# A change to a kernel

A Trainium2 kernel in Tile for eight cores. Each change is traced through the code before it is run; then its result is given, and at the end why.

## The inputs

From the reference program:

~~~python
kernel_name = 'mk_metaformer_d1_conv_nchw256_007682'
~~~

The reference program's inputs, by name, type and shape, before any split over the cores:

~~~text
x: bfloat16 [4, 256, 64, 64]
L0_conv_weight: bfloat16 [256, 256, 3, 3]
L0_conv_bias: bfloat16 [256]
L0_conv_offset_w: bfloat16 [18, 256, 3, 3]
L0_conv_offset_b: bfloat16 [18]
L0_ffn_router_w: bfloat16 [8, 256]
L0_ffn_w1: bfloat16 [8, 256, 256]
L0_ffn_b1: bfloat16 [8, 256]
L0_ffn_w2: bfloat16 [8, 256, 256]
L0_ffn_b2: bfloat16 [8, 256]
~~~

## The kernel

This version passes the check below.

~~~python
import numpy as np
import ml_dtypes
import concourse.bass as bass
import concourse.tile as tile
from concourse import mybir
from contextlib import ExitStack
F32 = mybir.dt.float32
F16 = mybir.dt.float16
BF16 = mybir.dt.bfloat16
U16 = mybir.dt.uint16
U32 = mybir.dt.uint32
I32 = mybir.dt.int32
ALU = mybir.AluOpType
ACTF = mybir.ActivationFunctionType
NT = 4
R = 8
WP = 72
E = 8
REACH = 3.0
SP = (0, 1)
C = 192
PAD = 0
M = 18 * 576
def input_shard_spec():
    return {"x": (("core_a", "core_b"), None, None, None)}
def V(ap, dims, off=0):
    return bass.AP(ap.tensor, ap.offset + off, [list(ap.ap[0])] + [list(d) for d in dims])
class K:
    def __init__(self, tc, ins, outs, es):
        self.tc, self.nc, self.ins, self.out, self.es = tc, tc.nc, ins, outs[0], es
    def constants(self):
        nc = self.nc
        tab = np.zeros((4, 32, 16, 2, 8), np.float32)
        m, r2, p8 = np.arange(16)[:, None, None], np.arange(2)[None, :, None], np.arange(8)[None, None, :]
        for g in range(4):
            for k in range(9):
                tab[g, k] = (2 * g + r2) + k // 3 - 1 - (m - 4) + 0 * p8
                tab[g, 9 + k] = p8 + 8 * (m % 2) - 4 - m // 2 + k % 3 - 1 + 0 * r2
        cen = (np.eye(256, dtype=np.float32) - 1.0 / 256).reshape(2, 128, 256).transpose(1, 0, 2)
        mk = np.zeros((128, 3), np.float32)
        mk[:, 1] = 1.0
        self.tab_d = nc.inline_tensor(tab.reshape(128, 256).astype(np.float16), "tab")
        self.cen_d = nc.inline_tensor(np.ascontiguousarray(cen).reshape(128, 512).astype(ml_dtypes.bfloat16), "cen")
        self.id16_d = nc.inline_tensor(np.eye(128, dtype=np.float16), "id16")
        self.idb_d = nc.inline_tensor(np.eye(128).astype(ml_dtypes.bfloat16), "idb")
        self.iota_d = nc.inline_tensor(np.tile(np.arange(8, dtype=np.float32), (128, 1)), "iota8")
        p, q = np.arange(128)[:, None], np.arange(128)[None, :]
        g16 = np.concatenate([p < q, np.ones((128, 128)), p % 16 == q % 16, np.tile(q % 16, (128, 1)),
                              np.tile(np.arange(96), (128, 1)), 2 * (p // 16 == np.arange(8))], 1)
        self.g16_d = nc.inline_tensor(g16.astype(np.float16), "g16")
        g32 = np.concatenate([2 * (p + 128 * np.arange(4)), np.tile(C * np.arange(8), (128, 1))], 1)
        self.g32_d = nc.inline_tensor(g32.astype(np.float32), "g32")
        i = np.arange(36)
        base = np.stack([8 * (i // 9) + (i % 9) // 3 - 1, i % 3 - 1], 1).reshape(72)
        tok = np.arange(512)
        rc = np.concatenate([tok // 64, tok % 64])
        p = np.arange(128)[:, None]
        src = np.concatenate([2 * np.arange(32)[None, :] + p // 64, p % 64], 1)
        far = np.concatenate([np.tile(base, (128, 1)), np.tile(rc, (128, 1)), src], 1)
        self.far_d = nc.inline_tensor(far.astype(np.float32), "far")
        self.top_d = nc.inline_tensor(np.tile(np.array([[0, 32]], np.float32), (128, 1)), "top")
        self.mask_d = nc.inline_tensor(mk, "hmask")
    def pools(self):
        tc, es = self.tc, self.es
        self.cst = es.enter_context(tc.sbuf_pool(name="cst", bufs=1))
        self.wk = es.enter_context(tc.sbuf_pool(name="wk", bufs=2))
        self.sp = es.enter_context(tc.sbuf_pool(name="sp", bufs=4))
        self.ps = es.enter_context(tc.psum_pool(name="ps", bufs=1))
        self.pacc = es.enter_context(tc.psum_pool(name="pacc", bufs=1))
        self.dr = es.enter_context(tc.tile_pool(name="dr", bufs=1, space=bass.MemoryType.DRAM))
    def loads(self, early):
        nc, ins, cst = self.nc, self.ins, self.cst
        pid = nc.sync.partition_id()
        half = nc.sync.snap(pid % 2)
        x = ins["x"]
        self.xr = xr = cst.tile([128, 2, 40, 64], BF16, name="xr")
        xv = x.rearrange("b (a p) h w -> p (b a) h w", p=128)
        for lo, n in ((0, 12), (12, 20)):
            nc.sync.dma_start(out=V(xr[:], [[2560, 2], [1, n * 64]], (4 + lo) * 64),
                              in_=xv[:, :, bass.ds(half * 32 + lo, n), :].rearrange("p a r w -> p a (r w)"))
        self.hm = cst.tile([128, 2], F32, name="hm")
        nc.sync.dma_start(out=self.hm[:], in_=self.mask_d[:, bass.ds(half, 2)])
        self.top = early.tile([128, 1], F32, name="top")
        nc.sync.dma_start(out=self.top[:], in_=self.top_d[:, bass.ds(half, 1)])
        self.o32 = early.tile([128, NT, 128], F32, name="o32")
        def halo(lo, at, q=nc.scalar):
            q.dma_start(out=V(xr[:], [[2560, 2], [1, 256]], at * 64),
                                in_=xv[:, :, lo:lo + 4, :].rearrange("p a r w -> p a (r w)"))
        halo(28, 0)
        self.cen = early.tile([128, 2, 256], BF16, name="cen")
        nc.scalar.dma_start(out=self.cen[:], in_=self.cen_d[:, :])
        self.idb = cst.tile([128, 128], BF16, name="idb")
        nc.scalar.dma_start(out=self.idb[:], in_=self.idb_d[:, :])
        self.own = early.tile([18, 256, 9], BF16, name="own")
        nc.scalar.dma_start(out=self.own[:], in_=ins["L0_conv_offset_w"].rearrange("o c a b -> o c (a b)"))
        halo(32, 36, nc.gpsimd)
        self.tab = early.tile([128, 16, 2, 8], F16, name="tab")
        nc.gpsimd.dma_start(out=self.tab[:], in_=self.tab_d[:, :])
        self.id16 = cst.tile([128, 128], F16, name="id16")
        nc.gpsimd.dma_start(out=self.id16[:], in_=self.id16_d[:, :])
        self.obn = cst.tile([1, 2, 9], BF16, name="obn")
        nc.gpsimd.dma_start(out=self.obn[:], in_=ins["L0_conv_offset_b"].rearrange("(u k s) -> u s k", s=2, u=1))
        self.wn = early.tile([128, 2, 256, 9], BF16, name="wn")
        wv = ins["L0_conv_weight"].rearrange("(h o) c a b -> o h c (a b)", o=128)
        for a in range(2):
            nc.gpsimd.dma_start(out=self.wn[:, a], in_=wv[:, a])
        self.onw = cst.tile([128, 128], BF16, name="onw")
        nc.vector.memset(self.onw[:], 1.0 / 256)
        self.one = cst.tile([1, 128], BF16, name="one")
        nc.vector.memset(self.one[:], 1.0)
        self.of = early.tile([128, NT, 2, WP], F16, name="of")
        nc.gpsimd.memset(self.of[:], 0.0)
        self.cT = early.tile([128, 16, 2, WP], F16, name="cT")
        for r2 in range(2):
            nc.gpsimd.tensor_copy(V(self.cT[:], [[144, 16], [8, 9], [1, 8]], r2 * WP), V(self.tab[:], [[16, 16], [0, 9], [1, 8]], r2 * 8))
    def late_loads(self):
        nc, ins, cst = self.nc, self.ins, self.cst
        self.rwn = cst.tile([8, 256], BF16, name="rwn")
        nc.gpsimd.dma_start(out=self.rwn[:], in_=ins["L0_ffn_router_w"][:, :])
        self.b1n = cst.tile([8, 256], BF16, name="b1n")
        nc.gpsimd.dma_start(out=self.b1n[:], in_=ins["L0_ffn_b1"][:, :])
        self.b2n = cst.tile([8, 256], BF16, name="b2n")
        nc.gpsimd.dma_start(out=self.b2n[:], in_=ins["L0_ffn_b2"][:, :])
        self.cbn = cst.tile([2, 128], BF16, name="cbn")
        nc.gpsimd.dma_start(out=self.cbn[:], in_=ins["L0_conv_bias"].rearrange("(a p) -> a p", p=128))
        self.g16 = cst.tile([128, 616], F16, name="g16")
        nc.gpsimd.dma_start(out=self.g16[:], in_=self.g16_d[:, :])
        self.g32 = cst.tile([128, 12], F32, name="g32")
        nc.gpsimd.dma_start(out=self.g32[:], in_=self.g32_d[:, :])
        self.iot = cst.tile([128, 8], F32, name="iot")
        nc.gpsimd.dma_start(out=self.iot[:], in_=self.iota_d[:, :])
        self.w1 = cst.tile([128, E, 2, 256], BF16, name="w1")
        nc.gpsimd.dma_start(out=self.w1[:], in_=ins["L0_ffn_w1"].rearrange("e (a p) f -> p e a f", p=128))
        self.w2 = cst.tile([128, E, 2, 256], BF16, name="w2")
        nc.gpsimd.dma_start(out=self.w2[:], in_=ins["L0_ffn_w2"].rearrange("e (a p) f -> p e a f", p=128))
    def small_weights(self):
        nc, cst, ps, idb = self.nc, self.cst, self.ps, self.idb
        self.owT = owT = cst.tile([128, 9, 2, 32], BF16, name="owT")
        nc.vector.memset(owT[:], 0.0)
        self.obT = cst.tile([1, 32], BF16, name="obT")
        nc.vector.memset(self.obT[:], 0.0)
        nc.vector.tensor_copy(self.obT[:, 0:18], self.obn[:].rearrange("u s k -> u (s k)"))
        pm = ps.tile([128, 18, 18], BF16, name="pm", tag="mi")
        for k in range(9):
            for a in range(2):
                nc.tensor.transpose(pm[:, k * 2 + a, :], V(self.own[:], [[9, 128]], (a * 128) * 9 + k), idb[0:18, 0:18])
        for a in range(2):
            nc.vector.tensor_copy(
                V(owT[:], [[64, 9], [9, 2], [1, 9]], a * 32),
                V(pm[:], [[36, 9], [1, 2], [2, 9]], a * 18))
    def other_weights(self):
        nc, cst, ps, idb = self.nc, self.cst, self.ps, self.idb
        self.rwT = cst.tile([128, 2, 8], BF16, name="rwT")
        self.b1T = cst.tile([128, 2, 8], F32, name="b1T")
        self.b2T = cst.tile([128, 2, 8], F32, name="b2T")
        self.cbT = cst.tile([128, 2], F32, name="cbT")
        pm2 = ps.tile([128, 64], BF16, name="pm2", tag="mi")
        for a in range(2):
            nc.tensor.transpose(pm2[:, a * 8:a * 8 + 8], self.rwn[:, a * 128:(a + 1) * 128], idb[0:8, 0:8])
            nc.tensor.transpose(pm2[:, 16 + a * 8:24 + a * 8], self.b1n[:, a * 128:(a + 1) * 128], idb[0:8, 0:8])
        for a in range(2):
            nc.tensor.transpose(pm2[:, 40 + a * 8:48 + a * 8], self.b2n[:, a * 128:(a + 1) * 128], idb[0:8, 0:8])
        nc.vector.tensor_copy(self.b2T[:], V(pm2[:], [[8, 2], [1, 8]], 40))
        nc.tensor.transpose(pm2[:, 32:34], self.cbn[:], idb[0:2, 0:2])
        nc.vector.tensor_copy(self.rwT[:], V(pm2[:], [[8, 2], [1, 8]]))
        nc.vector.tensor_copy(self.b1T[:], V(pm2[:], [[8, 2], [1, 8]], 16))
        nc.vector.tensor_copy(self.cbT[:], pm2[:, 32:34])
    def conv_weight(self, k):
        nc = self.nc
        if k == 0:
            self.wT = self.cst.tile([128, 9, 2, 256], BF16, name="wT")
        pw = self.ps.tile([128, 2, 256], BF16, name="pw", tag="ph")
        for a in range(2):
            for oh in range(2):
                nc.tensor.transpose(pw[:, a, oh * 128:(oh + 1) * 128],
                                    V(self.wn[:], [[9, 128]], oh * 2304 + a * 128 * 9 + k), self.idb[:])
        nc.scalar.copy(self.wT[:, k], pw[:])
    def rstd(self, pool, pvar, n, eps, masks=()):
        nc = self.nc
        v = pool.tile([128, n], F32, name="v")
        nc.vector.tensor_scalar(v[:], pvar[:], eps, None, op0=ALU.add)
        y = pool.tile([128, n], F32, name="y")
        yi = y[:].bitcast(I32)
        nc.vector.tensor_scalar(yi, v[:].bitcast(I32), 1, None, op0=ALU.logical_shift_right)
        nc.vector.tensor_scalar(yi, yi, -1.0, float(0x5F3759DF), op0=ALU.mult, op1=ALU.add)
        q = pool.tile([128, n], F32, name="q")
        for _ in range(2):
            nc.vector.tensor_tensor(q[:], y[:], y[:], op=ALU.mult)
            nc.vector.scalar_tensor_tensor(q[:], q[:], -0.5, v[:], op0=ALU.mult, op1=ALU.mult)
            nc.vector.scalar_tensor_tensor(y[:], q[:], 1.5, y[:], op0=ALU.add, op1=ALU.mult)
        for lo, msk in masks:
            nc.vector.tensor_scalar(y[:, lo:lo + 2], y[:, lo:lo + 2], msk, None, op0=ALU.mult)
        hl = pool.tile([128, 2, n], BF16, name="hl")
        nc.vector.tensor_copy(hl[:, 0], y[:])
        nc.vector.tensor_tensor(hl[:, 1], y[:], hl[:, 0], op=ALU.subtract)
        return hl
    def spread(self, hl, n, g0, tag):
        nc = self.nc
        prs = self.ps.tile([128, 512], F32, name="prs", tag=tag, bufs=2 if tag == "pp" else 1)
        for g in range(4):
            for p in range(2):
                nc.tensor.matmul(prs[:, g * 128:(g + 1) * 128], V(hl[:], [[0, 128]], p * n + g0 + g), self.idb[:],
                                 start=p == 0, stop=p == 1)
        return prs
    def variance(self, pvar, sq, g0):
        for g in range(4):
            for a in range(2):
                self.nc.tensor.matmul(pvar[:, g0 + g:g0 + g + 1], sq[:, a, g * 128:(g + 1) * 128], self.onw[:, 0:1],
                                      start=a == 0, stop=a == 1)
    def norm_begin(self, ms, early):
        nc, xr, n = self.nc, self.xr, 4 * len(ms)
        if ms[0] == 0:
            self.xn = early.tile([128, 2, 40, 64], F16, name="xn")
            self.xb = early.tile([128, 2, 8, 320], F16, name="xb")
            self.xc = {}
        pvar = None
        for i, m in enumerate(ms):
            sq = self.wk.tile([128, 2, 512], BF16, name="sq")
            if m < 2:
                pxc = self.pacc.tile([128, 2, 512], F32, name="pxc", tag="acc" if m == 0 else "py")
                half = lambda oh: pxc[:, oh]
            else:
                xc = early.tile([128, 2, 512], F16, name="xcs", bufs=3)
            for oh in range(2):
                if m >= 2:
                    ph = self.ps.tile([128, 512], F32, name="pxh", tag="pp", bufs=2)
                    half = lambda oh: ph[:]
                for a in range(2):
                    nc.tensor.matmul(half(oh), self.cen[:, a, oh * 128:(oh + 1) * 128],
                                     V(xr[:], [[1, 512]], a * 2560 + m * 512), start=a == 0, stop=a == 1)
                if m >= 2:
                    nc.scalar.copy(xc[:, oh], ph[:])
            self.xc[m] = pxc if m < 2 else xc
            nc.scalar.activation(sq[:], self.xc[m][:], ACTF.Square)
            if pvar is None:
                pvar = self.ps.tile([128, n], F32, name="pvar", tag="mi")
            self.variance(pvar, sq, 4 * i)
        return pvar
    def norm_rstd(self, ms, pvar, early):
        masks = [(0, self.hm[:, 0:1])] if 0 in ms else [(4 * ms.index(4) + 2, self.hm[:, 1:2])] if 4 in ms else []
        return self.rstd(early, pvar, 4 * len(ms), 1e-6, masks)
    def norm_end(self, ms, hl, early):
        nc, xn, xb, n = self.nc, self.xn, self.xb, 4 * len(ms)
        for i, m in enumerate(ms):
            prs = self.spread(hl, n, 4 * i, "mi" if m % 2 == 0 else "ph")
            if m < 2:
                prc = early.tile([128, 512], F32, name="prc", bufs=2)
                nc.scalar.copy(prc[:], prs[:])
                prs = prc
            nc.vector.tensor_tensor(V(xn[:], [[2560, 2], [1, 512]], m * 512), self.xc[m][:], V(prs[:], [[0, 2], [1, 512]]), op=ALU.mult)
        for m in ms:
            for a in range(2):
                nc.gpsimd.tensor_copy(V(xb[:], [[8, 8], [320, 8], [1, 8]], a * 2560 + m * 64),
                                      V(xn[:], [[64, 8], [8, 8], [1, 8]], a * 2560 + m * 512))
    def offsets(self, t):
        nc, xn = self.nc, self.xn
        po = self.ps.tile([128, 2, 64], F32, name="po", tag="mi")
        terms = [(k, a) for k in (4, 1, 7, 0, 2, 3, 5, 6, 8) for a in range(2)]
        for n, (k, a) in enumerate(terms):
            dy, dx = k // 3 - 1, k % 3 - 1
            c0, c1 = max(0, -dx), 64 - max(0, dx)
            for g in range(4):
                r0 = 4 + 8 * t + 2 * g + dy
                nc.tensor.matmul(V(po[32 * g:32 * g + 32], [[64, 2], [1, c1 - c0]], c0), self.owT[:, k, a, :],
                                 xn[:, a, r0:r0 + 2, c0 + dx:c1 + dx], start=n == 0, stop=False, skip_group_check=True)
        for g in range(4):
            nc.tensor.matmul(V(po[32 * g:32 * g + 32], [[1, 128]]), self.obT[:], self.one[:], start=False, stop=True, skip_group_check=True)
        nc.scalar.copy(V(self.of[:], [[WP, 2], [1, 64]], t * 2 * WP + 4), po[:])
        nc.scalar.copy(self.o32[:, t], V(po[:], [[1, 128]]))
    def hats(self, t, early):
        nc = self.nc
        if t == 0:
            self.hd = self.dr.tile([NT, 16, M], F16, name="hd")
        h = early.tile([128, 16, 2 * WP], F16, name="h", bufs=2)
        nc.vector.tensor_tensor(h[:], V(self.of[:], [[0, 16], [1, 2 * WP]], t * 2 * WP), V(self.cT[:], [[2 * WP, 16], [1, 2 * WP]]), op=ALU.add)
        hi = h[:].bitcast(U16)
        nc.vector.tensor_scalar(hi, hi, 0x7FFF, None, op0=ALU.bitwise_and)
        nc.vector.tensor_scalar(h[:], h[:], 1.0, 1.0, op0=ALU.min, op1=ALU.subtract)
        d = self.hd[t]
        for g in range(4):
            q = (nc.sync, nc.scalar)[g % 2] if t == 0 else nc.gpsimd
            q.dma_start(out=bass.AP(d.tensor, d.offset + 2 * g * WP, [[576, 18], [M, 16], [1, 2 * WP]]), in_=h[32 * g:32 * g + 18])
    def reach_flag(self, early):
        nc = self.nc
        ab = early.tile([128, NT * 128], F32, name="ab")
        nc.vector.tensor_scalar(ab[:].bitcast(I32), self.o32[:].rearrange("p t f -> p (t f)").bitcast(I32), 0x7FFFFFFF, None, op0=ALU.bitwise_and)
        mx = early.tile([128, 1], F32, name="mx1")
        nc.vector.reduce_max(mx[:], ab[:], axis=mybir.AxisListType.X)
        gt = early.tile([128, 1], BF16, name="gt")
        nc.vector.tensor_scalar(gt[:], mx[:], REACH, 256.0, op0=ALU.is_gt, op1=ALU.mult)
        pf = self.ps.tile([1, 1], F32, name="pf", tag="mi")
        nc.tensor.matmul(pf[:], gt[:], self.onw[:, 0:1], start=True, stop=True)
        fi = early.tile([1, 1], I32, name="fi")
        nc.vector.scalar_tensor_tensor(fi[:], V(self.S[0:1], [[1, 1]], 4), 0.0, pf[:], op0=ALU.min, op1=ALU.add)
        return fi
    def far_conv(self, flag):
        nc, tc, ps = self.nc, self.tc, self.ps
        xv = self.ins["x"].rearrange("b (a p) h w -> p (b a) (h w)", p=128)
        flag = nc.values_load(flag[0:1, 0:1], min_val=0, max_val=128)
        od = self.dr.tile([NT * 18, 512], F32, name="od")
        with tc.If(flag > 0), tc.sbuf_pool(name="far", bufs=1) as fp:
            far = fp.tile([128, 1129], F32, name="far")
            nc.gpsimd.dma_start(out=far[:], in_=self.far_d[:, :])
            do = od[:]
            for g in range(4):
                for s in range(2):
                    nc.gpsimd.dma_start(out=bass.AP(do.tensor, do.offset + s * 512 + g * 128, [[1024, 9], [18 * 512, NT], [1, 128]]),
                                        in_=self.o32[32 * g + 9 * s:32 * g + 9 * s + 9])
            xT = fp.tile([128, 32, 256], F16, name="fxT")
            vr = fp.tile([128, 32], F32, name="fvr")
            xf = fp.tile([128, 2, 128], BF16, name="xf")
            sq = fp.tile([128, 256], F32, name="fsq")
            with tc.For_i(0, 32, 1) as b:
                nc.gpsimd.dma_start(out=xf[:], in_=xv[:, :, bass.ds(b * 128, 128)])
                px = ps.tile([128, 256], F32, name="px", tag="ph")
                for a in range(2):
                    nc.tensor.matmul(px[:], xf[:, a, :], self.cen[:, a, :], start=a == 0, stop=a == 1)
                nc.scalar.activation(sq[:], px[:], ACTF.Square)
                nc.vector.reduce_sum(vr[:, bass.ds(b, 1)], sq[:], axis=mybir.AxisListType.X)
                nc.vector.tensor_copy(xT[:, bass.ds(b, 1), :].rearrange("p u c -> p (u c)"), px[:])
            nc.vector.tensor_scalar(vr[:], vr[:], 1.0 / 256, None, op0=ALU.mult)
            hl = self.rstd(fp, vr, 32, 1e-6)
            rs = fp.tile([128, 32], F32, name="frs")
            nc.vector.tensor_tensor(rs[:], hl[:, 0], hl[:, 1], op=ALU.add)
            nc.vector.tensor_tensor(xT[:], xT[:], V(rs[:], [[1, 32], [0, 256]]), op=ALU.mult)
            nc.vector.tensor_scalar(far[:, 72:584], far[:, 72:584], self.top[:], None, op0=ALU.add)
            p = fp.tile([128, 2, 512], F32, name="fp")
            h = [fp.tile([128, 512], F32, name=f"fh{i}") for i in range(2)]
            hx = fp.tile([128, 512], F16, name="fhx")
            S = fp.tile([128, 512], F16, name="fS")
            blk = fp.tile([128, 256], F16, name="blk")
            wk = fp.tile([128, 2, 256], BF16, name="fwk")
            smp = fp.tile([128, 2, 512], F16, name="fsmp")
            pa = self.acc
            pw = self.pacc.tile([128, 2, 512], F32, name="pw2", tag="py")
            def hat(dst, pos, src):
                nc.vector.tensor_scalar(h[0][:], pos, src, None, op0=ALU.subtract)
                nc.vector.tensor_scalar(h[1][:].bitcast(I32), h[0][:].bitcast(I32), 0x7FFFFFFF, None, op0=ALU.bitwise_and)
                nc.vector.tensor_scalar(dst, h[1][:], 1.0, 1.0, op0=ALU.min, op1=ALU.subtract)
            def zero(t):
                for a in range(2):
                    nc.vector.memset(t[:, a], 0.0)
            def add(dst, src):
                nc.vector.tensor_copy(h[0][:], src)
                nc.vector.tensor_tensor(dst, dst, h[0][:], op=ALU.add)
            with tc.For_i(0, NT, 1) as t:
                zero(pw)
                with tc.For_i(0, 9, 1) as k:
                    i = t * 9 + k
                    nc.gpsimd.dma_start(out=p[:], in_=od[bass.ds(i * 2, 2), :].rearrange("s f -> (s f)").partition_broadcast(128))
                    for s in range(2):
                        nc.vector.tensor_tensor(p[:, s], p[:, s], far[:, 72 + 512 * s:584 + 512 * s], op=ALU.add)
                        nc.vector.tensor_scalar(p[:, s], p[:, s], far[:, bass.ds(i * 2 + s, 1)], None, op0=ALU.add)
                    hat(hx[:], p[:, 1], far[:, 1128:1129])
                    nc.vector.tensor_copy(wk[:], self.wT[:, bass.ds(k, 1)].rearrange("p u a o -> p (u a) o"))
                    zero(pa)
                    with tc.For_i(0, 32, 1) as b:
                        hat(S[:], p[:, 0], far[:, bass.ds(b + 1096, 1)])
                        nc.vector.tensor_tensor(S[:], S[:], hx[:], op=ALU.mult)
                        nc.vector.tensor_copy(blk[:], xT[:, bass.ds(b, 1), :].rearrange("p u c -> p (u c)"))
                        for a in range(2):
                            pb = ps.tile([128, 512], F32, name="pb", tag="ph")
                            nc.tensor.matmul(pb[:], blk[:, a * 128:(a + 1) * 128], S[:], start=True, stop=True)
                            add(pa[:, a], pb[:])
                    nc.vector.tensor_copy(smp[:], pa[:])
                    for oh in range(2):
                        pb = ps.tile([128, 512], F32, name="pb", tag="ph")
                        for a in range(2):
                            nc.tensor.matmul(pb[:], wk[:, a, oh * 128:(oh + 1) * 128], smp[:, a, :], start=a == 0, stop=a == 1)
                        add(pw[:, oh], pb[:])
                xt = self.xr[:, :, bass.ds(t * 8 + 4, 8), :].rearrange("p a r w -> p a (r w)")
                nc.vector.tensor_tensor(xt, xt, pw[:], op=ALU.add)
            nc.vector.memset(self.wT[:].rearrange("p k a o -> p (k a o)"), 0.0)
            zero(self.acc)
    def blocks(self, t):
        nc = self.nc
        if t == 0:
            self.xT = self.cst.tile([128, NT, 8, 256], F16, name="xT")
        for jj in range(2):
            pt = self.ps.tile([128, 4, 256], F16, name="pt", tag="ph")
            for j4 in range(4):
                for a in range(2):
                    nc.tensor.transpose(pt[:, j4, a * 128:(a + 1) * 128],
                                        self.xb[:, a, jj * 4 + j4, 64 * t:64 * t + 128], self.id16[:])
            nc.any.tensor_copy(self.xT[:, t, jj * 4:jj * 4 + 4, :], pt[:])
    def sample(self, t, k):
        nc, sp = self.nc, self.sp
        groups = (0, 1, 3, 6) if t == 0 else (0, 3, 6)
        if k in groups:
            self.k0 = k
            n = 576 * (([*groups, 9])[groups.index(k) + 1] - k)
            self.xh = self.wk.tile([128, 2, 1728], F16, name="xh")
            self.yh = self.wk.tile([128, 1728], F16, name="yh")
            d = self.hd[t]
            for s in range(2):
                nc.sync.dma_start(out=self.xh[:, s, 0:n], in_=bass.AP(d.tensor, d.offset + s * M + (9 + k) * 576, [[0, 16], [2 * M, 8], [1, n]]))
            nc.sync.dma_start(out=self.yh[:, 0:n], in_=bass.AP(d.tensor, d.offset + k * 576, [[M, 16], [0, 8], [1, n]]))
        o = (k - self.k0) * 576
        S = sp.tile([128, 8, 9, 16], F16, name="S")
        nc.vector.tensor_tensor(V(S[:], [[16, 71], [8, 2], [1, 8]]), V(self.xh[:], [[8, 71], [1736, 2], [1, 8]], o),
                                V(self.yh[:], [[8, 71], [8, 2], [1, 8]], o), op=ALU.mult)
        self.S = S
        smp = sp.tile([128, 2, 512], F16, name="smp")
        for a in range(2):
            pp = self.ps.tile([128, 512], F32, name="pp", tag="pp", bufs=2)
            for n, j in enumerate((0, 2, 4, 6, 1, 3, 5, 7)):
                c0, c1 = max(0, 8 * j - 4), min(64, 8 * j + 12)
                nc.tensor.matmul(V(pp[:], [[64, 8], [1, c1 - c0]], c0), self.xT[:, t, j, a * 128:(a + 1) * 128],
                                 V(S[:], [[144, 8], [1, c1 - c0]], j * 16 + c0 - (8 * j - 4)),
                                 start=n == 0, stop=n == 7, skip_group_check=True)
            nc.scalar.copy(smp[:, a, :], pp[:])
        return smp
    def weigh(self, t, k, smp):
        nc = self.nc
        if k == 0:
            self.acc = self.pacc.tile([128, 2, 512], F32, name="acc", tag="acc")
        for oh in range(2):
            for a in range(2):
                nc.tensor.matmul(self.acc[:, oh, :], self.wT[:, k, a, oh * 128:(oh + 1) * 128], smp[:, a, :],
                                 start=k == 0 and a == 0, stop=k == 8 and a == 1)
    def post(self, t):
        nc, wk, ps, lt = self.nc, self.wk, self.ps, self.late
        acc = self.acc
        tt = lt.tile([128, 2, 512], F32, name="tt", bufs=4)
        tb = lt.tile([128, 2, 512], F16, name="tb")
        for a in range(2):
            nc.vector.scalar_tensor_tensor(tt[:, a, :], acc[:, a, :], self.cbT[:, a:a + 1],
                                           V(self.xr[:], [[1, 512]], a * 2560 + (4 + 8 * t) * 64),
                                           op0=ALU.add, op1=ALU.add)
        nc.vector.tensor_copy(tb[:], tt[:])
        sparse = t in SP
        if sparse:
            xin = lt.tile([128, PAD + 512, 2], F16, name="xin", bufs=2)
            lnw = V(xin[:], [[1, 2], [2, 512]], PAD * 2)
            lnc = lambda a, lo, n: V(xin[:], [[2, n]], (PAD + lo) * 2 + a)
        else:
            ln = lt.tile([128, 2, 512], F16, name="ln", bufs=2)
            lnw = ln[:]
            lnc = lambda a, lo, n: ln[:, a, lo:lo + n]
        pmean = ps.tile([128, 512], F32, name="pmean", tag="mi")
        for a in range(2):
            nc.tensor.matmul(pmean[:], self.onw[:], tb[:, a, :], start=a == 0, stop=a == 1)
        xc = lt.tile([128, 2, 512], F16, name="xc")
        nc.vector.tensor_tensor(xc[:], tt[:], V(pmean[:], [[0, 2], [1, 512]]), op=ALU.subtract)
        sq = wk.tile([128, 2, 512], BF16, name="sq")
        nc.scalar.activation(sq[:], xc[:], ACTF.Square)
        pvar = ps.tile([128, 4], F32, name="pvar", tag="mi")
        self.variance(pvar, sq, 0)
        hl = self.rstd(lt, pvar, 4, 1e-5)
        prs = self.spread(hl, 4, 0, "mi")
        nc.vector.tensor_tensor(lnw, xc[:], V(prs[:], [[0, 2], [1, 512]]), op=ALU.mult)
        nc.gpsimd.tensor_tensor(tt[:], tt[:], lnw, op=ALU.add)
        pl = ps.tile([128, 4, 8], F32, name="pl", tag="mi")
        for g in range(4):
            for a in range(2):
                nc.tensor.matmul(pl[:, g, :], lnc(a, g * 128, 128), self.rwT[:, a, :], start=a == 0, stop=a == 1)
        lg = lt.tile([128, 4, 8], F32, name="lg")
        nc.vector.tensor_copy(lg[:], pl[:])
        mx = lt.tile([128, 4, 8], F32, name="mx")
        mi = lt.tile([128, 4, 8], U32, name="mi")
        for g in range(4):
            nc.vector.max(mx[:, g, :], lg[:, g, :])
            nc.vector.max_index(mi[:, g, :], mx[:, g, :], lg[:, g, :])
        mif = lt.tile([128, 4, 2], F32, name="mif")
        nc.vector.tensor_copy(mif[:], mi[:, :, 0:2])
        dd = lt.tile([128, 4, 2], F32, name="dd")
        nc.vector.tensor_tensor(dd[:, :, 0], mx[:, :, 0], mx[:, :, 1], op=ALU.subtract)
        nc.vector.tensor_tensor(dd[:, :, 1], mx[:, :, 1], mx[:, :, 0], op=ALU.subtract)
        nc.scalar.activation(dd[:], dd[:], ACTF.Tanh, scale=0.5)
        nc.vector.tensor_scalar(dd[:], dd[:], 1.0, 0.5, op0=ALU.add, op1=ALU.mult)
        ws = lt.tile([128, 4], F32, name="ws")
        nc.vector.tensor_tensor(ws[:], dd[:, :, 0], dd[:, :, 1], op=ALU.add)
        nc.vector.tensor_scalar(ws[:], ws[:], 1e-12, None, op0=ALU.max)
        nc.vector.reciprocal(ws[:], ws[:])
        nc.vector.tensor_tensor(dd[:], dd[:], V(ws[:], [[1, 4], [0, 2]]), op=ALU.mult)
        cm = lt.tile([128, 4, 8], BF16, name="cm", bufs=4)
        oh = lt.tile([128, 2, 4, 8], F32, name="oh")
        e0 = lt.tile([128, 2, 4, 8], F32, name="e0")
        for s in range(2):
            nc.vector.tensor_tensor(oh[:, s], V(self.iot[:], [[0, 4], [1, 8]]), V(mif[:], [[2, 4], [0, 8]], s), op=ALU.is_equal)
            nc.vector.tensor_tensor(e0[:, s], oh[:, s], V(dd[:], [[2, 4], [0, 8]], s), op=ALU.mult)
        nc.vector.tensor_tensor(cm[:], e0[:, 0], e0[:, 1], op=ALU.add)
        st = dict(t=t, tt=tt, lnc=lnc, cm=cm)
        if sparse:
            self.route(st, xin, oh, mif, dd)
        else:
            self.spread_weights(st)
        return st
    def spread_weights(self, st):
        nc, ps, lt, t, cm = self.nc, self.ps, self.late, st["t"], st["cm"]
        pc = ps.tile([8, 512], BF16, name="pc", tag="mi")
        for g in range(4):
            nc.tensor.transpose(pc[:, g * 128:(g + 1) * 128], cm[:, g, :], self.idb[:])
        cmT = lt.tile([8, 512], BF16, name="cmT", bufs=3)
        nc.vector.tensor_copy(cmT[:], pc[:])
        if not hasattr(self, "cb_d"):
            self.cb_d = self.dr.tile([NT, 8, 512], BF16, name="cb_d")
        dq = nc.sync if t == NT - 1 else nc.gpsimd
        dq.dma_start(out=self.cb_d[t], in_=cmT[:])
        cb = lt.tile([128, 8, 512], BF16, name="cb", bufs=2)
        sc = self.cb_d[t]
        dq.dma_start(out=cb[:], in_=bass.AP(sc.tensor, sc.offset, [[0, 128], [1, 4096]]))
        st["cmT"], st["cb"] = cmT, cb
    def route(self, st, xin, oh, mif, dd):
        nc, ps, lt, g16 = self.nc, self.ps, self.late, self.g16
        tri, one, e16 = g16[:, 0:128], g16[:, 128:256], g16[:, 256:384]
        m = lt.tile([128, 4, 8], F16, name="m")
        nc.vector.tensor_tensor(m[:], oh[:, 0], oh[:, 1], op=ALU.add)
        first = st["t"] == SP[0]
        def bank(name):
            if first:
                return self.pacc.tile([128, 2, 512], F32, name=name, tag="py")[:]
            return ps.tile([128, 512], F32, name=name, tag="mi")[:]
        b = bank("pk")
        pk, po = V(b, [[8, 4], [1, 8]]), V(b[0:1], [[1, 1]], 256)
        nc.tensor.matmul(pk, tri, m[:], start=True, stop=False, skip_group_check=True)
        for d in range(1, 4):
            nc.tensor.matmul(V(b, [[8, 4 - d], [1, 8]], 8 * d), one, m[:, 0:4 - d], start=False, stop=d == 3, skip_group_check=True)
        pa = lt.tile([128, 4, 8], F32, name="pa2")
        nc.vector.tensor_tensor(pa[:], pk, V(self.g32[:], [[0, 4], [1, 8]], 4), op=ALU.add)
        sel = lt.tile([128, 2, 4, 8], F32, name="sel")
        nc.vector.tensor_tensor(sel[:], oh[:], V(pa[:], [[0, 2], [1, 32]]), op=ALU.mult)
        pos = lt.tile([128, 8], F32, name="pos")
        nc.vector.reduce_sum(pos[:], sel[:].rearrange("p s g e -> p (s g) e"), axis=mybir.AxisListType.X)
        rk = lt.tile([128, 2, 4], F32, name="rk")
        for s in range(2):
            nc.vector.scalar_tensor_tensor(rk[:, s], mif[:, :, s], -float(C), pos[:, s * 4:s * 4 + 4], op0=ALU.mult, op1=ALU.add)
        rm = lt.tile([128, 1], F32, name="rm")
        nc.vector.reduce_max(rm[:], rk[:].rearrange("p s g -> p (s g)"), axis=mybir.AxisListType.X)
        ov = lt.tile([128, 1], BF16, name="ov")
        nc.vector.tensor_scalar(ov[:], rm[:], float(C) - 0.5, 256.0, op0=ALU.is_gt, op1=ALU.mult)
        nc.tensor.matmul(po, ov[:], self.onw[:, 0:1], start=True, stop=True, skip_group_check=True)
        st["over"] = lt.tile([1, 1], I32, name="over", bufs=2)
        nc.vector.tensor_copy(st["over"][:], po)
        nc.vector.tensor_scalar(pos[:], pos[:], float(8 * C - 1), None, op0=ALU.min)
        pi = lt.tile([128, 3, 8], I32, name="pi")
        nc.vector.tensor_copy(pi[:, 0], pos[:])
        nc.vector.tensor_scalar(pi[:, 1], pi[:, 0], 15, None, op0=ALU.bitwise_and)
        nc.vector.tensor_scalar(pi[:, 2], pi[:, 0], 4, None, op0=ALU.logical_shift_right)
        lh = lt.tile([128, 2, 8], F32, name="lh")
        nc.vector.tensor_copy(lh[:], pi[:, 1:3])
        b = bank("pix")
        pix, pf = V(b, [[1, 96]]), V(b, [[1, 64]], 256)
        for n in range(8):
            A = lt.tile([128, 128], F16, name="A", bufs=2)
            B = lt.tile([128, 96], F16, name="B", bufs=2)
            nc.vector.tensor_scalar(A[:], g16[:, 384:512], lh[:, 0, n:n + 1], self.g32[:, n % 4:n % 4 + 1], op0=ALU.is_equal, op1=ALU.mult)
            nc.vector.tensor_scalar(B[:], g16[:, 512:608], lh[:, 1, n:n + 1], None, op0=ALU.is_equal)
            nc.tensor.matmul(pix, A[:], B[:], start=n == 0, stop=n == 7, skip_group_check=True)
        idx = lt.tile([128, 96], U16, name="idx", bufs=2)
        nc.vector.tensor_scalar(idx[:], pix, 2.0 * PAD, 2.0 * (PAD + 511), op0=ALU.add, op1=ALU.min)
        F = lt.tile([128, 8, 8], F16, name="F")
        nc.vector.tensor_tensor(F[:], V(pos[:], [[1, 8], [0, 8]]), V(g16[:], [[0, 8], [1, 8]], 608), op=ALU.mult)
        nc.tensor.matmul(pf, e16, F[:], start=True, stop=True, skip_group_check=True)
        idx2 = lt.tile([128, 64], U16, name="idx2", bufs=2)
        nc.vector.tensor_copy(idx2[:], pf)
        d16 = lt.tile([128, 4, 2], F16, name="d16")
        nc.vector.tensor_copy(d16[:], dd[:])
        wb = lt.tile([128, 2, 512, 2], F16, name="wb", bufs=2)
        for s in range(2):
            b = bank("pwb")
            for g in range(4):
                nc.tensor.matmul(V(b, [[1, 128]], g * 128), V(d16[:], [[0, 128]], g * 2 + s), self.id16[:], start=True, stop=True)
            nc.scalar.copy(wb[:, s], V(b, [[1, 512], [0, 2]]))
        st.update(xin=xin, idx=idx, idx2=idx2, wb=wb)
    def gather(self, st):
        st["xs"] = self.late.tile([128, 8 * C, 2], F16, name="xs", bufs=1)
        for c in range(3):
            self.nc.gpsimd.indirect_copy(st["xs"][:, c * 512:(c + 1) * 512], st["xin"][:], st["idx"][:, c * 32:(c + 1) * 32],
                                         i_know_this_is_slow=True)
    def few_in(self, st, e, tag):
        nc = self.nc
        if e == 0:
            st["ys"] = self.late.tile([128, 8 * C, 2], F16, name="ys", bufs=1)
        ph = V(self.ps.tile([128, 512], F32, name="ph", tag=tag, bufs=2 if tag == "pp" else 1)[:], [[C, 2], [1, C]])
        hs = V(self.sp.tile([128, 2, 512], BF16, name="hs")[:], [[C, 2], [1, C]])
        for f in range(2):
            for a in range(2):
                nc.tensor.matmul(V(ph, [[1, C]], f * C), self.w1[:, e, a, f * 128:(f + 1) * 128], V(st["xs"][:], [[2, C]], e * C * 2 + a),
                                 start=a == 0, stop=a == 1)
            nc.scalar.activation(V(hs, [[1, C]], f * C), V(ph, [[1, C]], f * C), ACTF.Gelu, bias=self.b1T[:, f, e:e + 1])
        st[e] = hs
    def few_out(self, st, e):
        nc = self.nc
        if e % 2 == 0:
            st["py"] = self.pacc.tile([128, 2, 512], F32, name="py", tag="py")
        for oh in range(2):
            o = st["py"][:, e % 2, oh * C:(oh + 1) * C]
            for f in range(2):
                nc.tensor.matmul(o, self.w2[:, e, f, oh * 128:(oh + 1) * 128], V(st[e], [[1, C]], f * C), start=f == 0, stop=f == 1)
            y = V(st["ys"][:], [[2, C]], e * C * 2 + oh)
            if oh:
                nc.scalar.activation(y, o, ACTF.Identity, bias=self.b2T[:, oh, e:e + 1])
            else:
                nc.vector.tensor_scalar(y, o, self.b2T[:, oh, e:e + 1], None, op0=ALU.add)
    def gather_back(self, st):
        st["ga"] = ga = self.late.tile([128, 2, 512, 2], F16, name="ga")
        for s in range(2):
            self.nc.gpsimd.indirect_copy(ga[:, s], st["ys"][:], st["idx2"][:, s * 32:(s + 1) * 32], i_know_this_is_slow=True)
    def merge(self, st):
        nc, ga = self.nc, st["ga"]
        nc.vector.tensor_tensor(ga[:], ga[:], st["wb"][:], op=ALU.mult)
        nc.vector.tensor_tensor(ga[:, 0], ga[:, 0], ga[:, 1], op=ALU.add)
        st["rs"] = self.late.tile([128, 2, 512], BF16, name="rs", bufs=3)
        nc.vector.tensor_tensor(st["rs"][:], st["tt"][:], V(ga[:], [[1, 2], [2, 512]]), op=ALU.add)
    def crowded(self, st, tag):
        nc, tc, ps, lt = self.nc, self.tc, self.ps, self.late
        fl = lt.tile([1, 1], I32, name="fl")
        nc.vector.scalar_tensor_tensor(fl[:], V(st["ga"][0:1], [[1, 1]]), 3.0e38, st["over"][:], op0=ALU.is_gt, op1=ALU.add)
        flag = nc.values_load(fl[0:1, 0:1], min_val=0, max_val=257)
        if not hasattr(self, "cd"):
            self.cd = self.dr.tile([8, 512], BF16, name="cd")
        cd = self.cd
        with tc.If(flag > 0):
            we = self.wk.tile([128, 2, 512], BF16, name="sq")
            hs = self.sp.tile([128, 2, 512], BF16, name="hs")
            be = lt.tile([128, 2], F32, name="be")
            cbe = lt.tile([128, 2, 512], F16, name="tb")[:, 0].bitcast(BF16)
            cmT = lt.tile([8, 512], BF16, name="cmT", bufs=3)
            py = self.pacc.tile([128, 2, 512], F32, name="pyc", tag=tag)
            tt = st["tt"]
            pc = ps.tile([8, 512], BF16, name="pc", tag="mi")
            for g in range(4):
                nc.tensor.transpose(pc[:, g * 128:(g + 1) * 128], st["cm"][:, g, :], self.idb[:])
            nc.vector.tensor_copy(cmT[:], pc[:])
            nc.gpsimd.dma_start(out=cd[:], in_=cmT[:])
            for oh in range(2):
                nc.tensor.matmul(py[:, oh, :], self.b2n[:, oh * 128:(oh + 1) * 128], cmT[:], start=True, stop=True)
            nc.vector.tensor_tensor(tt[:], tt[:], py[:], op=ALU.add)
            with tc.For_i(0, E, 1) as e:
                nc.gpsimd.dma_start(out=cbe, in_=cd[bass.ds(e, 1), :].rearrange("s f -> (s f)").partition_broadcast(128))
                nc.vector.tensor_copy(we[:, 0], self.w1[:, bass.ds(e, 1)].rearrange("p u a f -> p (u a f)"))
                nc.vector.tensor_copy(we[:, 1], self.w2[:, bass.ds(e, 1)].rearrange("p u a f -> p (u a f)"))
                nc.vector.tensor_copy(be[:], self.b1T[:, :, bass.ds(e, 1)].rearrange("p f u -> p (f u)"))
                for f in range(2):
                    ph = ps.tile([128, 512], F32, name="ph", tag="ph")
                    for a in range(2):
                        nc.tensor.matmul(ph[:], we[:, 0, a * 256 + f * 128:a * 256 + (f + 1) * 128], st["lnc"](a, 0, 512), start=a == 0, stop=a == 1)
                    nc.scalar.activation(hs[:, f, :], ph[:], ACTF.Gelu, bias=be[:, f:f + 1])
                nc.vector.tensor_tensor(hs[:], hs[:], V(cbe, [[0, 2], [1, 512]]), op=ALU.mult)
                for oh in range(2):
                    for f in range(2):
                        nc.tensor.matmul(py[:, oh, :], we[:, 1, f * 256 + oh * 128:f * 256 + (oh + 1) * 128], hs[:, f, :], start=f == 0, stop=f == 1)
                nc.vector.tensor_tensor(tt[:], tt[:], py[:], op=ALU.add)
            nc.vector.tensor_copy(st["rs"][:], tt[:])
    def expert_in(self, st, e, tag, lo=0, n=512):
        nc = self.nc
        hs = V(self.sp.tile([128, 2, 512], BF16, name="hs")[:], [[512, 2], [1, n]])
        for f in range(2):
            ph = self.ps.tile([128, n], F32, name="ph", tag=tag, bufs=2 if tag == "pp" else 1)
            for a in range(2):
                nc.tensor.matmul(ph[:], self.w1[:, e, a, f * 128:(f + 1) * 128], st["lnc"](a, lo, n), start=a == 0, stop=a == 1)
            nc.scalar.activation(hs[:, f, :], ph[:], ACTF.Gelu, bias=self.b1T[:, f, e:e + 1])
        nc.vector.tensor_tensor(hs, hs, V(st["cb"][:], [[0, 2], [1, n]], e * 512 + lo), op=ALU.mult)
        st[e] = hs
    def expert_out(self, st, e, lo=0, n=512):
        nc = self.nc
        if e == 0:
            if lo == 0:
                st["py"] = self.pacc.tile([128, 2, 512], F32, name="py", tag="py")
            for oh in range(2):
                nc.tensor.matmul(st["py"][:, oh, lo:lo + n], self.b2n[:, oh * 128:(oh + 1) * 128], st["cmT"][:, lo:lo + n],
                                 start=True, stop=False, skip_group_check=True)
        for oh in range(2):
            for f in range(2):
                nc.tensor.matmul(st["py"][:, oh, lo:lo + n], self.w2[:, e, f, oh * 128:(oh + 1) * 128], st[e][:, f, :],
                                 start=False, stop=e == E - 1 and f == 1, skip_group_check=True)
    def finish(self, t, st, lo=0, n=512):
        nc, tc = self.nc, self.tc
        if t in SP:
            rs = st["rs"]
        else:
            rs = self.late.tile([128, 2, n], BF16, name="rs" if n == 512 else "rsh", bufs=3 if n == 512 else 2)
            nc.vector.tensor_tensor(rs[:], st["tt"][:, :, lo:lo + n], st["py"][:, :, lo:lo + n], op=ALU.add)
        if lo == 0:
            self.recv = self.late.tile([128, 8192], BF16, name="recv")
        recv = V(self.recv[:], [[2 * n, 8], [n, 2], [1, n]], lo * 16)
        with tc.collective(replica_groups=[list(range(8))], shared_outs=[recv], sems=1) as cc:
            (sem,) = cc.sems
            inc = cc.remote_dma_broadcast_einops(V(self.recv[:], [[2 * n, 8], [1, 2 * n]], lo * 16), rs[:].rearrange("p a f -> p (a f)"),
                                                 remote_sem=sem, repeat="R p f -> S p R f")
            cc.wait_inc(sem, inc, acquire=[recv])
        ov = self.out.rearrange("b (a p) (h t r) w -> t b h a p (r w)", p=128, h=2, t=NT)
        for b in range(4):
            for h in range(2):
                nc.sync.dma_start(out=ov[t, b, h].rearrange("a p f -> p a f")[:, :, lo:lo + n],
                                  in_=V(self.recv[:], [[n, 2], [1, n]], lo * 16 + (2 * b + h) * 2 * n))
    def run(self):
        tc = self.tc
        self.constants()
        self.pools()
        st, moe = {}, []
        def steps(t):
            if t not in SP:
                runs = [(0, 512)] if t < NT - 1 else [(0, 256), (256, 256)]
                work = [(e, *r) for r in runs for e in range(E)]
                def out(i):
                    e, lo, n = work[i]
                    self.expert_out(st[t], e, lo, n)
                    if e == E - 1:
                        self.finish(t, st[t], lo, n)
                for i, (e, lo, n) in enumerate(work):
                    def f(tag, i=i, e=e, lo=lo, n=n):
                        self.expert_in(st[t], e, tag, lo, n)
                        if i:
                            out(i - 1)
                    yield f
                yield lambda tag: out(len(work) - 1)
                return
            for e in range(E):
                def f(tag, e=e):
                    self.few_in(st[t], e, tag)
                    if e:
                        self.few_out(st[t], e - 1)
                yield f
            def g(tag):
                self.few_out(st[t], E - 1)
                self.gather_back(st[t])
            yield g
        def slot(t, k, smp):
            i = t * 9 + k + 1
            nxt = self.sample(i // 9, i % 9) if i < 9 * NT else None
            self.weigh(t, k, smp)
            return nxt
        with tc.sbuf_pool(name="early", bufs=1) as early:
            self.loads(early)
            self.small_weights()
            near, rest = [0, 1], [2, 3, 4]
            hl = self.norm_rstd(near, self.norm_begin(near, early), early)
            self.norm_end(near, hl, early)
            self.offsets(0)
            self.hats(0, early)
            pv = self.norm_begin(rest, early)
            self.blocks(0)
            for k in range(2):
                self.conv_weight(k)
            hl = self.norm_rstd(rest, pv, early)
            smp = self.sample(0, 0)
            self.norm_end(rest, hl, early)
            self.late_loads()
            self.offsets(1)
            self.hats(1, early)
            for k in range(2, 9):
                self.conv_weight(k)
            self.blocks(1)
            for k in range(9):
                smp = slot(0, k, smp)
                if k == 0:
                    self.offsets(2)
                    self.hats(2, early)
                    self.blocks(2)
                if k == 2:
                    self.offsets(3)
                    self.hats(3, early)
                    self.blocks(3)
                if k == 7:
                    flag = self.reach_flag(early)
                    self.other_weights()
            self.far_conv(flag)
        self.late = self.es.enter_context(tc.sbuf_pool(name="late", bufs=1, reuse_waits="tile"))
        todo = {t: list(steps(t)) for t in range(NT)}
        def do(t, n=1, tag="ph"):
            for _ in range(min(n, len(todo[t]))):
                todo[t].pop(0)(tag)
        st[0] = self.post(0)
        self.gather(st[0])
        for t in range(1, NT):
            for k in range(9):
                smp = slot(t, k, smp)
                if t == 2 and 2 < k < 8:
                    do(0, 2)
                if t == 3:
                    if k == 0:
                        self.gather(st[1])
                    if 2 < k < 8:
                        do(1, 2)
                    if k == 3:
                        self.merge(st[0])
                    if k == 4:
                        self.crowded(st[0], "py")
                        self.finish(0, st[0])
            st[t] = self.post(t)
        do(2, 4, "pp")
        self.merge(st[1])
        self.crowded(st[1], "acc")
        self.finish(1, st[1])
        do(2, 9, "pp")
        do(3, 99, "pp")
def kernel(tc, ins, outs):
    with ExitStack() as es:
        K(tc, ins, outs, es).run()
~~~

## The check

Each version is built for the chip and then run in the instruction-level simulator with its race detector on. The run must end, and the outputs must be finite and agree with the reference within bounds. A version can fail by a data race, a semaphore race, a deadlock, NaN or inf, wrong values, a read of memory that it has not written, or a refusal by the build. The simulator fills memory that was never written with NaN and refuses most reads of bytes that still belong to an earlier tile. Tile gives a tile its slot at its first write; tiles of one tag take their slots in the order in which the code first writes them, while other ready work may be reordered; a deadlock over slots is found when the kernel is built. The race detector takes semaphore waits and drains, with what follows from them, as order. Queue order serves between TensorE's matmuls and transposes, except in the row-tile case below; on another engine it does not order a compute instruction's write after an earlier compute instruction's read, whatever the distance. It also counts as data races, when nothing orders them, two engines on one PSUM bank and 32-partition quadrant, reads included; two matmuls from different row tiles of one tiling mode into one bank and quadrant; and two Pool instructions in which different Q7 cores both read or both write the same 16 partitions, the cores being counted from each operand's start partition. A wait on an engine's compute instruction covers its earlier compute instructions. Most reads of SBUF or PSUM bytes last written under another tensor's name are refused, padding included.

## Change 1, to the kernel above

~~~diff
--- before.py
+++ after.py
@@ -58,6 +58,7 @@
         src = np.concatenate([2 * np.arange(32)[None, :] + p // 64, p % 64], 1)
         far = np.concatenate([np.tile(base, (128, 1)), np.tile(rc, (128, 1)), src], 1)
         self.far_d = nc.inline_tensor(far.astype(np.float32), "far")
+        self.sel_d = nc.inline_tensor(np.repeat(np.eye(8), 128, 1).astype(ml_dtypes.bfloat16), "sel")
         self.top_d = nc.inline_tensor(np.tile(np.array([[0, 32]], np.float32), (128, 1)), "top")
         self.mask_d = nc.inline_tensor(mk, "hmask")
     def pools(self):
@@ -487,20 +488,12 @@
             self.spread_weights(st)
         return st
     def spread_weights(self, st):
-        nc, ps, lt, t, cm = self.nc, self.ps, self.late, st["t"], st["cm"]
+        nc, ps, lt, cm = self.nc, self.ps, self.late, st["cm"]
         pc = ps.tile([8, 512], BF16, name="pc", tag="mi")
         for g in range(4):
             nc.tensor.transpose(pc[:, g * 128:(g + 1) * 128], cm[:, g, :], self.idb[:])
-        cmT = lt.tile([8, 512], BF16, name="cmT", bufs=3)
+        st["cmT"] = cmT = lt.tile([8, 512], BF16, name="cmT", bufs=3)
         nc.vector.tensor_copy(cmT[:], pc[:])
-        if not hasattr(self, "cb_d"):
-            self.cb_d = self.dr.tile([NT, 8, 512], BF16, name="cb_d")
-        dq = nc.sync if t == NT - 1 else nc.gpsimd
-        dq.dma_start(out=self.cb_d[t], in_=cmT[:])
-        cb = lt.tile([128, 8, 512], BF16, name="cb", bufs=2)
-        sc = self.cb_d[t]
-        dq.dma_start(out=cb[:], in_=bass.AP(sc.tensor, sc.offset, [[0, 128], [1, 4096]]))
-        st["cmT"], st["cb"] = cmT, cb
     def route(self, st, xin, oh, mif, dd):
         nc, ps, lt, g16 = self.nc, self.ps, self.late, self.g16
         tri, one, e16 = g16[:, 0:128], g16[:, 128:256], g16[:, 256:384]
@@ -599,10 +592,10 @@
             self.nc.gpsimd.indirect_copy(ga[:, s], st["ys"][:], st["idx2"][:, s * 32:(s + 1) * 32], i_know_this_is_slow=True)
     def merge(self, st):
         nc, ga = self.nc, st["ga"]
-        nc.vector.tensor_tensor(ga[:], ga[:], st["wb"][:], op=ALU.mult)
-        nc.vector.tensor_tensor(ga[:, 0], ga[:, 0], ga[:, 1], op=ALU.add)
+        nc.gpsimd.tensor_tensor(ga[:], ga[:], st["wb"][:], op=ALU.mult)
+        nc.gpsimd.tensor_tensor(ga[:, 0], ga[:, 0], ga[:, 1], op=ALU.add)
         st["rs"] = self.late.tile([128, 2, 512], BF16, name="rs", bufs=3)
-        nc.vector.tensor_tensor(st["rs"][:], st["tt"][:], V(ga[:], [[1, 2], [2, 512]]), op=ALU.add)
+        nc.gpsimd.tensor_tensor(st["rs"][:], st["tt"][:], V(ga[:], [[1, 2], [2, 512]]), op=ALU.add)
     def crowded(self, st, tag):
         nc, tc, ps, lt = self.nc, self.tc, self.ps, self.late
         fl = lt.tile([1, 1], I32, name="fl")
@@ -651,7 +644,10 @@
             for a in range(2):
                 nc.tensor.matmul(ph[:], self.w1[:, e, a, f * 128:(f + 1) * 128], st["lnc"](a, lo, n), start=a == 0, stop=a == 1)
             nc.scalar.activation(hs[:, f, :], ph[:], ACTF.Gelu, bias=self.b1T[:, f, e:e + 1])
-        nc.vector.tensor_tensor(hs, hs, V(st["cb"][:], [[0, 2], [1, n]], e * 512 + lo), op=ALU.mult)
+        if e % 2 == 0:
+            st["cb"] = self.pacc.tile([128, 2, 512], F32, name="cb", tag="acc")
+        nc.tensor.matmul(st["cb"][:, e % 2, 0:n], self.sel[:, e, :], st["cmT"][:, lo:lo + n], start=True, stop=True)
+        nc.vector.tensor_tensor(hs, hs, V(st["cb"][:], [[0, 2], [1, n]], e % 2 * 512), op=ALU.mult)
         st[e] = hs
     def expert_out(self, st, e, lo=0, n=512):
         nc = self.nc
@@ -758,6 +754,8 @@
                     self.other_weights()
             self.far_conv(flag)
         self.late = self.es.enter_context(tc.sbuf_pool(name="late", bufs=1, reuse_waits="tile"))
+        self.sel = self.late.tile([8, 8, 128], BF16, name="sel")
+        self.nc.gpsimd.dma_start(out=self.sel[:].rearrange("q e p -> q (e p)"), in_=self.sel_d[:, :])
         todo = {t: list(steps(t)) for t in range(NT)}
         def do(t, n=1, tag="ph"):
             for _ in range(min(n, len(todo[t]))):
@@ -774,14 +772,14 @@
                         self.gather(st[1])
                     if 2 < k < 8:
                         do(1, 2)
-                    if k == 3:
+                    if k == 2:
                         self.merge(st[0])
-                    if k == 4:
+                    if k == 6:
                         self.crowded(st[0], "py")
                         self.finish(0, st[0])
             st[t] = self.post(t)
-        do(2, 4, "pp")
         self.merge(st[1])
+        do(2, 6, "pp")
         self.crowded(st[1], "acc")
         self.finish(1, st[1])
         do(2, 9, "pp")
~~~

### Trace

1. The diff in order, facts only.
 a. `constants`: new DRAM table `sel_d`, shape [8, 1024], bf16.
 b. `spread_weights`: the DRAM bounce `cb_d` and the SBUF tile `cb` (2 slots of 8192 B) go. `cmT` stays in `late`, bufs=3.
 c. `merge`: three `tensor_tensor` move from Vector to Pool, over `ga`, `wb`, `tt`, `rs`.
 d. `expert_in`: `cb` becomes a PSUM tile [128, 2, 512] F32 in `pacc`, tag "acc", one per pair of experts. A matmul of `self.sel[:, e, :]` with `st["cmT"]` fills it.
 e. `run`: `self.sel = self.late.tile([8, 8, 128], BF16, name="sel")` plus a Pool-queue DMA, right after `late` opens.
 f. Loop for t=3: `merge(st[0])` moves from k=3 to k=2, `crowded`/`finish(0)` from k=4 to k=6.
 g. Tail: `merge(st[1])` goes first, `do(2, 4)` becomes `do(2, 6)`.

2. Table contents. `np.repeat(np.eye(8), 128, 1)` gives row q, column e*128+p equal to 1 where q = e. `self.sel[:, e, :]` is [8, 128] with row e all ones. The product over K=8 with `cmT[:, lo:lo+n]` puts `cmT[e, tok]` on all 128 partitions, which is what the DRAM broadcast gave. Both operands are bf16 from partition 0, and the output is at most 512 F32 columns in one bank. Values are right.

3. The multiply. `hs` is in SBUF and `V(st["cb"][:], [[0, 2], [1, n]], e % 2 * 512)` is the only PSUM input, so the one-PSUM-input limit for VectorE is kept. For n=256 the matmul fills columns 0:256 of half e%2 and the read takes those same columns. Nothing unwritten is read.

4. Tag "acc" order. During the k loop `do` runs only t=0 and t=1 steps, which call `few_in` and not `expert_in`. The first `cb` therefore follows acc of t=3, which `post(3)` reads. In `do(2, 6)`, e=0..5 take three `cb` tiles, each filled and read for two experts before the next. `crowded(st[1], "acc")` then takes pyc, and e=6 opens a fresh `cb`. Stopping at 6 leaves no half-used pair.

5. Tag "py" with `crowded(st[0], "py")` at k=6. Each trip pops two steps from k=3: few_out 0 at k=3; 1, 2 at k=4; 3, 4 at k=5; 5, 6 at k=6. The py tile opened by few_out 6 still awaits few_out 7, whose call comes after the If. At the old k=4 the tile opened by few_out 2 likewise awaited few_out 3. Few_out 7 needs only `hs` of expert 7, written before the If, and allocates nothing, so it can be placed ahead of the If. No dependency forces it behind.

6. `ga`, bufs=1. `gather_back(st[1])` falls at t=3, k=7, and the last read of the earlier `ga`, in `crowded`, is at k=6. Order holds. `merge(st[0])` at k=2 still follows `gather_back(st[0])`, done at t=2, k=7.

7. Pool `merge`. All operands start at partition 0 and cover 128, so core k touches its own 16 partitions in each instruction. All are SBUF; mixed F32 and F16 inputs already occur in `nc.gpsimd.tensor_tensor(tt[:], tt[:], lnw, ...)`. In-place use is elementwise on identical patterns. Semaphores between Pool and Vector come from the tile tracking.

8. `cmT`, bufs=3. Allocations: post(2) A, crowded(0) B, post(3) C, crowded(1) D. A is now read up to e=7 of t=2, beyond D. If D had to take A's slot, A's release would need the matmul of e=6, whose `cb` follows pyc in tag "acc", inside the same If: a cycle. Slots are handed out from a free pool, though, and B is free after the first If, so D can take B's slot. This suspicion is not certain.

9. The new tile's name. What else in `late` is called "sel"? In `route`, with `lt = self.late`: `sel = lt.tile([128, 2, 4, 8], F32, name="sel")`. Neither gives a tag or bufs, and the pool is opened with `bufs=1`. Does the name serve as the tag? `crowded` reuses slots that way: `self.wk.tile(..., name="sq")`, `lt.tile(..., name="tb")[:, 0]` and `name="hs"` sit under the names of other tiles with no tag. So the resident selector and the scratch of `route` share one slot.

10. Running that slot. First write under tag "sel": the DMA into `self.sel`, before `post(0)`. Second: `nc.vector.tensor_tensor(sel[:], oh[:], ...)` in `route` during `post(0)`. Third: the same in `post(1)`. The second must wait for the release of `self.sel`, which depends on all its readers, the last being the matmul of e=7 in the second run of t=3.

11. Can those readers come before `route(0)` finishes? `route(0)` gives `sel` → `pos` → `pi`, `lh` → `idx` → `gather` → `xs` → `few_in`, which writes `hs`. The experts of t=2 and t=3 take `hs` from the same `sp` tag with four slots, after the 16 `few_in` tiles in write order. Their gelu therefore waits on `few_in(0)`, which waits on `sel`. Even taking only the selector matmuls: the `cb` tiles after the first need the "acc" slot, whose earlier `cb` is released only after `hs` is multiplied. So `self.sel` is not released before `route(0)` completes, and `route(0)` does not start its `sel` before that release. The cycle has no timing in it.

12. Space: 16384 B leave `late` and at most 2048 B enter. No pressure.

13. Ranking. The arithmetic, banks, Pool merge and moved calls hold. The `cmT` lifetime is a possible cycle only. The shared "sel" slot is a cycle on every schedule, met when the build allocates slots at `post(0)`. The forecast is a deadlock found at build.

Verdict before the run: it deadlocks (chance of passing: 4 in 100).

### Result

The version deadlocked.

~~~text
concourse.bass_interp.DeadlockException: Deadlock detected!
Tile sel_1447 (needed by I-1448, InstTensorTensor from kernel.py::515) is waiting for a slot of tag 'sel' (without tag= or offset=, a tile's tag is its name) of pool 'late' (bufs=1); all of that tag's slots are held by sel_1347.
Tile mif_1863 (needed by I-1864, InstTensorCopy from kernel.py::466) is waiting for a slot of tag 'mif' (without tag= or offset=, a tile's tag is its name) of pool 'late' (bufs=1); all of that tag's slots are held by mif_1418.
Tile d16_1961 (needed by I-1962, InstTensorCopy from kernel.py::551) is waiting for a slot of tag 'd16' (without tag= or offset=, a tile's tag is its name) of pool 'late' (bufs=1); all of that tag's slots are held by d16_1516.
If the tiles on a line above must be live at the same time, raise bufs= for their tag or give some of them another tag.
Core 0, ins I-1450, InstTensorReduce from kernel.py::517 deadlocked waiting for instruction I-1448, InstTensorTensor from kernel.py::515 to complete in instruction I-1450
Core 0, ins I-1452, InstTensorScalarPtr from kernel.py::520 deadlocked waiting for instruction I-1450, InstTensorReduce from kernel.py::517 to complete in instruction I-1452
Core 0, ins I-1453, InstTensorScalarPtr from kernel.py::520 deadlocked waiting for instruction I-1450, InstTensorReduce from kernel.py::517 to complete in instruction I-1453
Core 0, ins I-1455, InstTensorReduce from kernel.py::522 deadlocked waiting for instruction I-1452, InstTensorScalarPtr from kernel.py::520 to complete in instruction I-1455
Core 0, ins I-1455, InstTensorReduce from kernel.py::522 deadlocked waiting for instruction I-1453, InstTensorScalarPtr from kernel.py::520 to complete in instruction I-1455
Core 0, ins I-1457, InstTensorScalarPtr from kernel.py::524 deadlocked waiting for instruction I-1455, InstTensorReduce from kernel.py::522 to complete in instruction I-1457
[cut]
~~~

## Trying a fix

Steps 9 to 11 found it: `sel_1347` is `self.sel`, holding the only slot of tag 'sel' in pool `late`; `sel_1447` is the scratch tile of `route`, whose multiply I-1448 waits for it. The resident selector needs a tag of its own, since its readers come later.

~~~diff
--- before.py
+++ after.py
@@ -755,5 +755,5 @@
             self.far_conv(flag)
         self.late = self.es.enter_context(tc.sbuf_pool(name="late", bufs=1, reuse_waits="tile"))
-        self.sel = self.late.tile([8, 8, 128], BF16, name="sel")
+        self.sel = self.late.tile([8, 8, 128], BF16, name="esel")
         self.nc.gpsimd.dma_start(out=self.sel[:].rearrange("q e p -> q (e p)"), in_=self.sel_d[:, :])
         todo = {t: list(steps(t)) for t in range(NT)}
~~~

No other tile is named "esel", so `route` gets the "sel" slot for its scratch, and the waits for `mif` and `d16` behind it should clear. The selector adds 2048 B where 16384 B left. A hidden risk is `cmT`: post(2) and post(3) hold two of three slots at `crowded(st[1], "acc")`, but the tile of the first `crowded` is free by then. The If at k=6 before few_out 7 keeps the shape of the old one at k=4. Chance of passing: 82 in 100.

The patched version passed the check.

The run confirms that the shared tag was the fault, and the slots of `mif` and `d16` raised no deadlock once it was gone. The patch cures the fault: the selector gets a slot of its own, and no wait is added. It gives up 256 B of `late` and no part of the change. The pass does not prove that `cmT` keeps a free slot under other schedules, and the patched version was not run on a chip.

## Why change 1 failed

Without `tag=` or `offset=`, a tile's tag is its name, as the message states, and tiles of one tag share its `bufs` slots. A slot passes on when the last reader of its tile is done. Before the change, the one tile in `late` named "sel" was the scratch of `route`, read soon after it was written, so one slot was enough for each `post` in turn. The change put `self.sel` on that slot first. Its last reader is the selector matmul of e=7 in the second run of t=3, and that matmul comes after work that needs the result of `route` for t=0. `route` in turn waits for the slot before it can write its scratch, so neither can go first.

On a chip. The build stops while the instructions are being ordered, so no program exists and nothing reaches a chip.

The trace in hindsight. The forecast was right. Step 9 decided it, by asking what else in `late` is called "sel" and reading the name as the tag; steps 10 and 11 closed the cycle. The open doubt of step 8, whether D can take the slot of B in `cmT`, is settled for this build: the patched version keeps those lines and passes. It also keeps the few_out 7 order of step 5, the Pool `merge` of step 7 and the "acc" order of step 4. The mif and d16 lines of the message were not foreseen.

To carry over. When a change adds a long-lived tile to a pool, search every other `tile` call on that pool, under aliases such as `lt` too, for the same tag; without `tag=` or `offset=` the name is the tag. Once all the `bufs` slots of a tag are held, here the one slot, the next tile of that tag waits for the last use of a tile that holds one. That is a deadlock where every such last use itself depends on the waiting tile.
